# Reordering the x normalisation, context loads and routing rank sums around expert 0's first block

A Trainium2 kernel in raw Bass, reviewed for correctness before it was run.

## The reference

~~~python
import numpy as np
import jax
import jax.numpy as jnp
def _softmax(x, axis=-1):
    return jax.nn.softmax(x, axis=axis)
def _gelu(x):
    return jax.nn.gelu(x, approximate=True)
def _silu(x):
    return jax.nn.silu(x)
def _sigmoid(x):
    return jax.nn.sigmoid(x)
def _layernorm(x, axis=-1, eps=1e-05):
    m = jnp.mean(x, axis=axis, keepdims=True)
    v = jnp.var(x, axis=axis, keepdims=True)
    return (x - m) / jnp.sqrt(v + eps)
def _scatter_add(tgt, idx, src, axis=0):
    return tgt.at[idx].add(src)
def _segment_sum(src, seg, n):
    return jax.ops.segment_sum(src, seg, n)
kernel_name = 'mk_flamingo_gated_d1_seqx_r4_17a505'
def setup_inputs(seed: int=0):
    np.random.seed(seed)
    _w = jnp.asarray
    def _rec_inputs():
        import jax
        import jax.numpy as jnp
        _rk = jax.random.key(seed)
        x = 7.22e-05 + 1 * jax.random.normal(jax.random.fold_in(_rk, 1), (8, 112, 256), jnp.float32)
        _lenS = 112 - jax.random.randint(jax.random.fold_in(_rk, 7), (8,), 0, max(1, 112 // 4) + 1, jnp.int32)
        _lenS2 = 375 - jax.random.randint(jax.random.fold_in(_rk, 8), (8,), 0, max(1, 375 // 4) + 1, jnp.int32)
        _ctx_1024P = jax.random.normal(jax.random.fold_in(_rk, 11), (8, 16, 256), jnp.float32)
        _ctx_1024c = jax.random.dirichlet(jax.random.fold_in(_rk, 511), 0.3 * jnp.ones((16,), jnp.float32), (8, 375))
        _ctx_1024t = jnp.einsum('bsk,bkd->bsd', _ctx_1024c, _ctx_1024P)
        _ctx_1024t = _ctx_1024t * jax.lax.rsqrt(jnp.mean(jnp.square(_ctx_1024t)) + 1e-12) * 0.953939
        ctx_1024 = -4.77421e-07 + 0.031248 * (_ctx_1024t + 0.3 * jax.random.normal(jax.random.fold_in(_rk, 611), (8, 375, 256), jnp.float32))
        _g = jax.random.normal(jax.random.fold_in(_rk, 9001), (2, 1), jnp.float32)
        _g = jnp.sign(_g) * jnp.maximum(jnp.abs(_g), 1.0) + (_g == 0) * 1.0
        g_xattn = _g[0]
        g_ffn = _g[1]
        return (x, ctx_1024, g_xattn, g_ffn)
    x, ctx_1024, g_xattn, g_ffn = _rec_inputs()
    def _L0_xattn_setup():
        import jax, jax.numpy as jnp
        import numpy as np
        E, T, H, F = (8, 256, 256, 1024)
        key = jax.random.key(seed)
        k1, k2, k3 = jax.random.split(key, 3)
        x = jax.random.normal(k1, (E, T, H), dtype=jnp.float32)
        w1 = jax.random.normal(k2, (E, F, H), dtype=jnp.float32) * (1.0 / np.sqrt(H))
        w2 = jax.random.normal(k3, (E, F, H), dtype=jnp.float32) * (1.0 / np.sqrt(F))
        return {'x': x, 'w1': w1, 'w2': w2}
    _L0_xattn_all = _L0_xattn_setup()
    _L0_xattn_in = {k: v for k, v in _L0_xattn_all.items() if k in ()}
    del _L0_xattn_all
    def _L0_ffn_setup():
        import jax, jax.numpy as jnp
        import numpy as np
        B, S, D, H, E = (4, 512, 256, 1024, 8)
        key = jax.random.key(seed)
        ks = jax.random.split(key, 8)
        s_d = 1.0 / np.sqrt(D)
        s_h = 1.0 / np.sqrt(H)
        return {'x': jax.random.normal(ks[0], (B, S, D), dtype=jnp.float32), 'gate_w': jax.random.uniform(ks[1], (E, D), jnp.float32, -s_d, s_d), 'gate_b': jax.random.uniform(ks[2], (E,), jnp.float32, -s_d, s_d), 'w1': jax.random.uniform(ks[3], (E, H, D), jnp.float32, -s_d, s_d), 'b1': jax.random.uniform(ks[4], (E, H), jnp.float32, -s_d, s_d), 'w2': jax.random.uniform(ks[5], (E, D, H), jnp.float32, -s_h, s_h), 'b2': jax.random.uniform(ks[6], (E, D), jnp.float32, -s_h, s_h)}
    _L0_ffn_all = _L0_ffn_setup()
    _L0_ffn_in = {k: v for k, v in _L0_ffn_all.items() if k in ('gate_w', 'gate_b', 'w1', 'b1', 'w2', 'b2')}
    del _L0_ffn_all
    return {'x': x, 'ctx_1024': ctx_1024, 'g_xattn': g_xattn, 'g_ffn': g_ffn, 'L0_ffn_gate_w': _L0_ffn_in['gate_w'], 'L0_ffn_gate_b': _L0_ffn_in['gate_b'], 'L0_ffn_w1': _L0_ffn_in['w1'], 'L0_ffn_b1': _L0_ffn_in['b1'], 'L0_ffn_w2': _L0_ffn_in['w2'], 'L0_ffn_b2': _L0_ffn_in['b2']}
def reference(x, ctx_1024, g_xattn, g_ffn, L0_ffn_gate_w, L0_ffn_gate_b, L0_ffn_w1, L0_ffn_b1, L0_ffn_w2, L0_ffn_b2):
    import jax
    import jax.numpy as jnp
    def _L0_xattn_ref(x, w1, w2):
        import jax, jax.numpy as jnp
        import numpy as np
        E, T, H, F = (8, 256, 256, 1024)
        h = jnp.einsum('eth,efh->etf', x, w1)
        g = jax.nn.gelu(h, approximate=True)
        out = jnp.einsum('etf,efh->eth', g, w2)
        return out
    def _L0_ffn_ref(x, gate_w, gate_b, w1, b1, w2, b2):
        import jax, jax.numpy as jnp
        import numpy as np
        B, S, D, H, E = (4, 512, 256, 1024, 8)
        b, s, d = x.shape
        xf = x.reshape(-1, d)
        logits = xf @ gate_w.T + gate_b
        top1 = jnp.argmax(logits, axis=-1)
        out = jnp.zeros_like(xf)
        n_experts = w1.shape[0]
        for e in range(n_experts):
            h = jax.nn.relu(xf @ w1[e].T + b1[e])
            y = h @ w2[e].T + b2[e]
            out = out + jnp.where((top1 == e)[:, None], y, jnp.zeros((), y.dtype))
        return out.reshape(b, s, d)
    x = x + jnp.tanh(g_xattn[0]) * _L0_xattn_ref(_layernorm(x, axis=-1), ctx_1024, ctx_1024)
    x = x + jnp.tanh(g_ffn[0]) * _L0_ffn_ref(_layernorm(x, axis=-1), L0_ffn_gate_w, L0_ffn_gate_b, L0_ffn_w1, L0_ffn_b1, L0_ffn_w2, L0_ffn_b2)
    return x
_drawn_inputs = setup_inputs
def setup_inputs(seed=0):
    import zlib
    import numpy as np
    out = dict(_drawn_inputs(seed))
    spreads = {}
    factors = {'L0_ffn_b1': 5.832, 'L0_ffn_b2': 4.603}
    for name, (base, spread) in spreads.items():
        noise = np.random.default_rng([zlib.crc32(name.encode()), seed]).standard_normal(out[name].shape)
        drawn = base * np.exp(spread * noise) if base else spread * noise
        out[name] = jnp.asarray(drawn.astype(out[name].dtype))
    for name, factor in factors.items():
        out[name] = (out[name] * factor).astype(out[name].dtype)
    return out
~~~

## The kernel before

This version passed the check below.

Parts that the change does not touch are left out, as marked.

~~~python
from contextlib import ExitStack
import concourse.bass as bass
from concourse import mybir
P = 128
ALU = mybir.AluOpType
ACT = mybir.ActivationFunctionType
AX_X = mybir.AxisListType.X
F32 = mybir.dt.float32
BF16 = mybir.dt.bfloat16
I32 = mybir.dt.int32
U32 = mybir.dt.uint32
EPS = 1e-5
B, S, D = 8, 112, 256
CTX = 375
E, H = 8, 1024
TOKENS = B * S
KD, KH = D // P, H // P
CC, CR = 3, CTX // 3
DL = D + E
CW = KD * CTX + CC * DL
ROW = D + 4
MEAN, VAR, RSTD, VEPS, X0 = 0, 1, 2, 3, 4
RAW = X0 + D
SL = S + E
CHUNKS = TOKENS // P
WARM = 6
AHEAD = 4
EARLY = 3
BLOCKS = E + 1
MAX_OVER = CHUNKS - 1
SLOTS = CHUNKS * E
SMALL = KD * E + E + E * KH + 2
LEAST = -3.4e38
NOWHERE = 65536.0
def gated_cross_attention_moe(nc, x, ctx, small, w1t, w2t, b2, out):
    x2_dram = nc.dram_tensor("x2_rows", (TOKENS, ROW), F32, kind="Internal").ap()
    with ExitStack() as stack:
        def sb(name, shape, dt=F32):
            return stack.enter_context(nc.sbuf_tensor(name, shape, dt))
        def ps(name, shape):
            return stack.enter_context(nc.psum_tensor(name, shape, F32))
        def sem(name):
            return stack.enter_context(nc.semaphore(name))
        w1 = sb("w1", [P, E, KD * H])
        w2 = sb("w2", [P, E, KH * D])
        b2b = sb("b2b", [P, E * D])
        smalls = sb("smalls", [P, SMALL])
        gw, gb = smalls[:, 0:KD * E], smalls[:, KD * E:(KD + 1) * E]
        b1, gates = smalls[:, (KD + 1) * E:SMALL - 2], smalls[:, SMALL - 2:SMALL]
        tg = sb("tg", [P, 2])
        region = sb("region", [P, B * CW])
        cxs = region[:, :].rearrange("p (b n) -> p b n", b=B)
        cxT, cx = cxs[:, :, 0:KD * CTX], cxs[:, :, KD * CTX:CW]
        hid = region[:, 0:2 * H].rearrange("p (q n) -> p q n", q=2)
        hidT = region[:, 2 * H:4 * H].rearrange("p (q k n) -> p q k n", q=2, k=KH)
        xg = region[:, 4 * H:4 * H + (BLOCKS + 2) * ROW].rearrange("p (j n) -> p j n", j=BLOCKS + 2)
        xgn = region[:, 7 * H:7 * H + 2 * D].rearrange("p (q n) -> p q n", q=2)
        xgT = region[:, 7 * H + 2 * D:7 * H + 4 * D].rearrange("p (q n) -> p q n", q=2)
        xn2 = w2[:, E - 1, 0:EARLY * D].rearrange("p (b n) -> p b n", b=EARLY)
        gel = w1[:, E - 1, 0:2 * CC * S].rearrange("p (q n) -> p q n", q=2)
        pick_x = w1[:, E - 1, H:H + EARLY * P].rearrange("p (b n) -> p b n", b=EARLY)
        xn = w1[:, E - 2, 0:B * D].rearrange("p (b n) -> p b n", b=B)
        x2 = sb("x2", [P, B, ROW + E])
# ... lines 64 to 90 left out
        rank = sb("rank", [P, B])
        is_e0 = sb("is_e0", [P, EARLY])
        mask_e0 = sb("mask_e0", [1, EARLY, E])
        room = sb("room", [1, 1])
        shift = sb("shift", [1, EARLY, E], BF16)
        cnt_shift = sb("cnt_shift", [1, E], BF16)
        rank_i = sb("rank_i", [P, B], I32)
# ... lines 98 to 121 left out
        banks = [ps(f"bank{i}", [P, 512]) for i in range(8)]
        xnT_ps, xg0_ps, rk_ps = (banks[i] for i in (0, 2, 7))
        at_ps = banks[3:5]
        gm_ps = banks[7]
        sc_ps = [banks[1], banks[5]]
        tok0_ps, tok_ps = banks[0], banks[1]
        cnt_ps = tok_ps[:, 2 * SLOTS:2 * SLOTS + E]
        h_ps = banks[0:2]
        hT_ps = banks[2:6]
        y_ps, xgT_ps = banks[6], banks[7]
        y_over_ps = banks[7]
        def ranks(b):
            return banks[6] if b == B - 1 else rk_ps
        x_in = [sem("x_in0"), sem("x_in1"), sem("x_in2"), sem("x_in4")]
        small_in, b2_in = sem("small_in"), sem("b2_in")
        cxT_in = [sem("cxT_in0"), sem("cxT_in1")]
        cx_in = [sem(f"cx_in{b}") for b in range(B)]
        w1_in = [sem(f"w1_in{e}") for e in range(E)]
        w2_in = [sem(f"w2_in{e}") for e in range(E)]
        pool_step = sem("pool_step")
        ident_ok, gmean_ok, consts_ok = sem("ident_ok"), sem("gmean_ok"), sem("consts_ok")
        tg_ok, veps_ok = sem("tg_ok"), sem("veps_ok")
        s1_ok, stats_ok, rstd_ok, xn_ok = sem("s1_ok"), sem("stats_ok"), sem("rstd_ok"), sem("xn_ok")
        xnT_done, xnT_ok = sem("xnT_done"), sem("xnT_ok")
        sc_done, gel_ok = sem("sc_done"), sem("gel_ok")
        at_done, x2_ok = sem("at_done"), sem("x2_ok")
        s2_ok, stats2_ok, rstd2_ok, xn2_ok = sem("s2_ok"), sem("stats2_ok"), sem("rstd2_ok"), sem("xn2_ok")
        gm_done, gwc_ok = sem("gm_done"), sem("gwc_ok")
        cg_ok, lg_done, xl_ok = sem("cg_ok"), sem("lg_done"), sem("xl_ok")
        x2_stored = sem("x2_stored")
        dve_step = sem("dve_step")
        lg_ok, mx_ok, cand_ok = sem("lg_ok"), sem("mx_ok"), sem("cand_ok")
        first_ok, oh_ok, is_e0_ok, empty0_ok = sem("first_ok"), sem("oh_ok"), sem("is_e0_ok"), sem("empty0_ok")
        rk_done, rank_read, rank_ok = sem("rk_done"), sem("rank_read"), sem("rank_ok")
        pick_x_ok, picks0_ok, placed = sem("pick_x_ok"), sem("picks0_ok"), sem("placed")
        pick_last_ok, place_last_ok, cnt_done = sem("pick_last_ok"), sem("place_last_ok"), sem("cnt_done")
        room_ok, shift_ok, cnt_shift_ok = sem("room_ok"), sem("shift_ok"), sem("cnt_shift_ok")
        tok0_done, rows0_ok, to_rows0_ok = sem("tok0_done"), sem("rows0_ok"), sem("to_rows0_ok")
        picks_ok, tok_done, tok_read = sem("picks_ok"), sem("tok_done"), sem("tok_read")
        rows_ok, ctrl_ok = sem("rows_ok"), sem("ctrl_ok")
# ... lines 162 to 164 left out
        late_in = sem("late_in")
        over_in = [sem("over_in0"), sem("over_in1")]
        over_idx = sem("over_idx")
        xgn_ok, xgT_done, xgT_ok = sem("xgn_ok"), sem("xgT_done"), sem("xgT_ok")
        h_done = sem("h_done")
        h0_ok, h1_ok = sem("h0_ok"), sem("h1_ok")
        hT_done = sem("hT_done")
        hTa_ok, hTd_ok = sem("hTa_ok"), sem("hTd_ok")
        y_done, base_ok, o_ok = sem("y_done"), sem("base_ok"), sem("o_ok")
        out_done = [sem("out_done0"), sem("out_done1")]
        block = stack.enter_context(nc.Block())
        @block.sync
        def _(sp):
            def load_context(b):
                sp.dma_start(cxs[:, b, :], ctx[b]).then_inc(cx_in[b], 16)
            def load_expert(e):
                sp.dma_start(w1[:, e, :], w1t[e]).then_inc(w1_in[e], 16)
                sp.dma_start(w2[:, e, :], w2t[e]).then_inc(w2_in[e], 16)
            def load_x(b, n):
                return sp.dma_start(x2[0:S, b:b + n, X0:RAW], x[b * S:(b + n) * S].rearrange("(b p) d -> p b d", p=S))
            load_x(0, 1).then_inc(x_in[0], 16)
            load_x(1, 1).then_inc(x_in[1], 16)
            for b in range(2):
                sp.dma_start(cxT[:, b, :], ctx[b, :, 0:KD * CTX]).then_inc(cxT_in[b], 16)
            load_x(2, 2).then_inc(x_in[2], 16)
            for b in range(2):
                sp.dma_start(cx[:, b, :], ctx[b, :, KD * CTX:CW]).then_inc(cx_in[b], 16)
            load_context(2)
            load_x(4, 4).then_inc(x_in[3], 16)
            for b in range(3, B):
                load_context(b)
            load_expert(0)
            sp.dma_start(b2b[:], b2.partition_broadcast(P)).then_inc(b2_in, 16)
            load_expert(1)
            sp.dma_start(w1[:, 2, :], w1t[2]).then_inc(w1_in[2], 16)
            sp.wait_ge(xnT_done, B)
            sp.wait_ge(xgT_done, 1)
            sp.wait_ge(first_in[1], 16)
            sp.wait_ge(xg_in[0], 16)
            sp.dma_start(w2[:, 2, :], w2t[2]).then_inc(w2_in[2], 16)
            for e in range(3, E):
                load_expert(e)
        @block.gpsimd
        def _(pool):
            pool.memset(ident[:], 0.0).then_inc(pool_step, 1)
# ... lines 210 to 219 left out
            pool.iota(iota_r[:], [[1, P]], base=0, channel_multiplier=0,
                      allow_small_or_imprecise_dtypes=True).then_inc(consts_ok, 1)
            pool.iota(iota_e[:], [[-1, E]], base=E, channel_multiplier=0,
                      allow_small_or_imprecise_dtypes=True).then_inc(consts_ok, 1)
            pool.iota(iota_k[:], [[P, SLOTS]], base=-P * E, channel_multiplier=0,
                      allow_small_or_imprecise_dtypes=True).then_inc(consts_ok, 1)
            pool.iota(iota_b[:], [[1, B]], base=0, channel_multiplier=0,
                      allow_small_or_imprecise_dtypes=True).then_inc(consts_ok, 1)
            pool.iota(iota_j[:], [[1, MAX_OVER]], base=0, channel_multiplier=0,
                      allow_small_or_imprecise_dtypes=True).then_inc(consts_ok, 1)
            pool.iota(idw[:, :, 0], [[0, B]], base=1, channel_multiplier=1,
                      allow_small_or_imprecise_dtypes=True).then_inc(consts_ok, 1)
            pool.iota(idw[:, :, 1], [[S, B]], base=0, channel_multiplier=0,
                      allow_small_or_imprecise_dtypes=True).then_inc(consts_ok, 1)
            pool.iota(row_1[:], [[0, 1]], base=1, channel_multiplier=1,
                      allow_small_or_imprecise_dtypes=True).then_inc(consts_ok, 1)
            pool.memset(upto[:], 1.0).then_inc(pool_step, 1)
            pool.wait_ge(pool_step, 5)
# ... lines 238 to 243 left out
            def inverse_std(v):
# ... lines 245 to 247 left out
                return pool.tensor_tensor(v[:, 2:3], v[:, 3:4], power[0:S, :], ALU.pow)
            def of_x(b):
                pool.wait_ge(stats_ok, b + 1)
                inverse_std(mv[0:S, b, :]).then_inc(rstd_ok, 1)
            def of_x2(b):
                pool.wait_ge(stats2_ok, b + 1)
                inverse_std(x2[0:S, b, MEAN:X0]).then_inc(rstd2_ok, 1)
            def pick(b, group):
                pool.wait_ge(rank_ok, group)
                pool.tensor_scalar(pick_r0[0:S, b, :], iota_r[0:S, :], rank[0:S, b:b + 1], None,
                                   ALU.is_equal).then_inc(picks0_ok, 1)
            def place():
                n = B - 1
                pool.wait_ge(oh_ok, 5)
                pool.tensor_tensor(pick_e0[0:S, 0:n, :, :], oh[0:S, 0:n, :].unsqueeze(2).to_broadcast([S, n, 2, E]),
                                   idw[0:S, 0:n, :].unsqueeze(3).to_broadcast([S, n, 2, E]), ALU.mult).then_inc(placed, 1)
            for b in range(AHEAD):
                of_x(b)
            for b in range(B - 1):
                of_x2(b)
                if b < 2:
                    of_x(2 * b + 4)
                    of_x(2 * b + 5)
                if b == 4:
                    for c in range(EARLY):
                        pick(c, 1)
            for b in range(3, 6):
                pick(b, 2)
            of_x2(B - 1)
            place()
            pick(6, 3)
            def gather(to, idx):
                return pool.indirect_dma_start(
                    out=to, out_offset=None, in_=x2_dram, in_offset=bass.IndirectOffsetOnAxis(ap=idx, axis=0),
                    bounds_check=TOKENS - 1, oob_is_err=False)
            def scatter(rows, idx):
                return pool.indirect_dma_start(
                    out=out, out_offset=bass.IndirectOffsetOnAxis(ap=idx, axis=0), in_=rows, in_offset=None,
                    bounds_check=TOKENS - 1, oob_is_err=False)
            pool.wait_ge(x2_stored, 16 * B)
            pool.wait_ge(rows0_ok, 1)
            for e in (1, 2, 0, *range(3, E)):
                if e >= 4:
                    pool.wait_ge(xg_in[e % 2], 16 * (e // 2 - 1))
                landed = first_in[e] if e < 2 else xg_in[e % 2]
                gather(xg[:, e, :], from_row0[:, e:e + 1]).then_inc(landed, 16)
            pool.wait_ge(rows_ok, 1)
# ... lines 295 to 308 left out
            for j in range(BLOCKS):
                pool.wait_ge(o_ok, j + 1)
                rows = to_row0[:, j:j + 1] if j < E else to_row[:, E:E + 1]
                scatter(xg[:, j, X0:ROW], rows).then_inc(out_done[0], 16)
            def over_scatter(m):
# ... lines 314 to 327 left out
        def _(act):
# ... lines 329 to 340 left out
            def gelu(b):
# ... lines 342 to 345 left out
                act.activation(gel[0:CR, b % 2, :].rearrange("p (c n) -> p c n", c=CC), scored[:, :, 0:S],
                               ACT.Gelu_apprx_tanh).then_inc(gel_ok, 1)
                act.wait_ge(cx_in[b], 16)
                act.activation(cx[0:CR, b, :].rearrange("p (c n) -> p c n", c=CC)[:, :, D:DL], scored[:, :, S:SL],
                               ACT.Copy).then_inc(cg_ok, 1)
            def store_x2(b):
                act.wait_ge(rstd2_ok, b + 1)
                act.dma_start(x2_dram[b * S:(b + 1) * S, :], x2[0:S, b, 0:ROW]).then_inc(x2_stored, 16)
            def expert_0():
                act.wait_ge(is_e0_ok, 1)
                for b in range(EARLY):
                    act.wait_ge(picks0_ok, b + 1)
                    act.activation(pick_x[0:S, b, :], pick_r0[0:S, b, :], ACT.Copy,
                                   scale=is_e0[0:S, b:b + 1]).then_inc(pick_x_ok, 1)
# ... lines 360 to 375 left out
            store_x2(B - 1)
            def relu(j, q, e, later=True, pairs=(0, 2)):
                if later:
                    act.wait_ge(y_done, j - 1)
                for k in pairs:
                    act.wait_ge(hT_done, 4 * j + k + 1)
                    for r in range(2):
                        act.activation(hidT[:, q, 2 * k + r, :], hT_ps[k][:, r * P:(r + 1) * P], ACT.Relu,
                                       bias=b1[:, bass.ds(e * KH + 2 * k + r, 1)]).then_inc((hTa_ok, hTd_ok)[k % 2], 1)
            relu(0, 0, 0, later=False, pairs=range(4))
            xgT_copy(1, 1)
# ... lines 387 to 415 left out
        def _(dve):
            def stats_x(b):
                dve.wait_ge(x_in[b if b < 2 else 2 + b // 4], 16)
                if b >= 1:
                    dve.wait_ge(stats_ok, b)
                dve.bn_stats(stats[0:S, :], x2[0:S, b, X0:RAW]).then_inc(s1_ok, 1)
                dve.wait_ge(s1_ok, b + 1)
                dve.bn_aggr(mv[0:S, b, 0:2], stats[0:S, :]).then_inc(stats_ok, 1)
            def norm_x(b):
                dve.wait_ge(rstd_ok, b + 1)
                dve.tensor_scalar(xn[0:S, b, :], x2[0:S, b, X0:RAW], mv[0:S, b, 0:1], mv[0:S, b, 2:3],
# ... lines 427 to 431 left out
            def add_attention(b):
                dve.wait_ge(at_done, b + 1)
                dve.wait_ge(xl_ok, b + 1)
                dve.scalar_tensor_tensor(out=x2[0:S, b, X0:ROW + E], in0=at_ps[b % 2][0:S, 0:DL], scalar=tg[0:S, 0:1],
                                         in1=x2[0:S, b, X0:ROW + E], op0=ALU.mult, op1=ALU.add).then_inc(x2_ok, 1)
            def stats_x2(b):
                dve.wait_ge(x2_ok, b + 1)
                if b >= 1:
                    dve.wait_ge(stats2_ok, b)
# ... lines 441 to 444 left out
            def residual(b):
                add_attention(b)
                stats_x2(b)
                join_x2(b)
            def norm_x2(b):
                dve.wait_ge(rstd2_ok, b + 1)
                dve.tensor_scalar(xn2[0:S, b, :], x2[0:S, b, X0:RAW], x2[0:S, b, MEAN:MEAN + 1],
# ... lines 452 to 468 left out
            def one_hot(b, n, group):
                dve.wait_ge(first_ok, group)
                dve.tensor_tensor(oh[0:S, b:b + n], iota_e[0:S, :].unsqueeze(1).to_broadcast([S, n, E]),
                                  first[0:S, b:b + n].unsqueeze(2).to_broadcast([S, n, E]),
                                  ALU.is_equal).then_inc(oh_ok, 1)
            def is_expert_0():
                dve.wait_ge(first_ok, 1)
                dve.tensor_scalar(is_e0[0:S, :], first[0:S, 0:EARLY], float(E), None,
                                  ALU.is_equal).then_inc(is_e0_ok, 1)
            def route(b, n, group):
# ... lines 479 to 483 left out
            def skip_room():
                dve.wait_ge(rk_done, 1)
                dve.tensor_scalar(room[:], rk_ps[0:1, B * E:B * E + 1], -1.0, float(P), ALU.mult,
                                  ALU.add).then_inc(room_ok, 1)
# ... lines 488 to 490 left out
                dve.scalar_tensor_tensor(out=cnt_shift[:], in0=mask_e0[:, 0, :], scalar=-float(P), in1=shift[:, 0, :],
                                         op0=ALU.mult, op1=ALU.add).then_inc(cnt_shift_ok, 1)
            def own_count(b, n, group):
                dve.wait_ge(rk_done, group)
                dve.tensor_tensor(rk[0:S, b:b + n], rk_ps[0:S, b * E:(b + n) * E].rearrange("p (b e) -> p b e", b=n),
                                  oh[0:S, b:b + n], ALU.mult).then_inc(rank_read, 1)
            def rank_of(b, n, group):
                dve.wait_ge(rank_read, group)
                dve.tensor_reduce(rank[0:S, b:b + n], rk[0:S, b:b + n], AX_X, ALU.add).then_inc(rank_ok, 1)
            def rank_one(b, group):
                dve.wait_ge(rk_done, group)
                dve.tensor_tensor_reduce(out=rk[0:S, b, :], in0=ranks(b)[0:S, b * E:(b + 1) * E], in1=oh[0:S, b, :],
                                         scale=1.0, scalar=0.0, op0=ALU.mult, op1=ALU.add,
                                         accum_out=rank[0:S, b:b + 1]).then_inc(rank_ok, 1)
            def place_last():
                dve.wait_ge(oh_ok, 6)
                dve.tensor_tensor(pick_e0[0:S, B - 1, :, :], oh[0:S, B - 1, :].unsqueeze(1).to_broadcast([S, 2, E]),
                                  idw[0:S, B - 1, :].unsqueeze(2).to_broadcast([S, 2, E]), ALU.mult).then_inc(place_last_ok, 1)
            def pick_last():
                dve.wait_ge(rank_ok, 4)
                dve.tensor_scalar(pick_r0[0:S, B - 1, :], iota_r[0:S, :], rank[0:S, B - 1:B], None,
                                  ALU.is_equal).then_inc(pick_last_ok, 1)
            stats_x(0)
            stats_x(1)
            dve.wait_ge(gm_done, 1)
            for q in range(2):
                dve.tensor_tensor(xnT[:, q, :].rearrange("p (k n) -> p k n", k=KD)[:, :, S:SL],
                                  gw.rearrange("p (k e) -> p k e", k=KD),
                                  gm_ps[:, 0:E].unsqueeze(1).to_broadcast([P, KD, E]), ALU.subtract).then_inc(gwc_ok, 1)
            norm_x(0)
            norm_x(1)
            stats_x(2)
            stats_x(3)
            norm_x(2)
            norm_x(3)
            dve.wait_ge(tg_ok, 1)
            dve.wait_ge(consts_ok, 11)
            x_logits(0)
            for b in range(B):
                add_attention(b)
                stats_x2(b)
                join_x2(b)
                if b + 1 < B:
                    x_logits(b + 1)
                if b < 2:
                    stats_x(2 * b + 4)
                    stats_x(2 * b + 5)
                if b < EARLY:
                    norm_x2(b)
                if b < 2:
                    norm_x(2 * b + 4)
                    norm_x(2 * b + 5)
                if b == 3:
                    route(0, 3, 1)
                    is_expert_0()
                if b == 4:
                    skip_room()
                    own_count(0, 3, 1)
                    rank_of(0, 3, 1)
                    route(3, 1, 2)
                if b == 5:
                    route(4, 1, 3)
                    route(5, 1, 4)
                if b == 6:
                    own_count(3, 3, 2)
                    rank_of(3, 3, 2)
            route(6, 1, 5)
            route(7, 1, 6)
            place_last()
            rank_one(6, 3)
            rank_one(7, 4)
            pick_last()
            dve.wait_ge(tok0_done, 1)
            dve.tensor_scalar(from_row0[:], tok0_ps[:, 0:E], -1.0, 0.0, ALU.add, ALU.max).then_inc(rows0_ok, 1)
            dve.tensor_scalar(empty0[:], tok0_ps[:, 0:E], 0.0, NOWHERE, ALU.is_equal, ALU.mult).then_inc(empty0_ok, 1)
            dve.wait_ge(empty0_ok, 1)
            dve.scalar_tensor_tensor(out=to_row0[:], in0=tok0_ps[:, 0:E], scalar=-1.0, in1=empty0[:], op0=ALU.add,
                                     op1=ALU.add).then_inc(to_rows0_ok, 1)
            steps = [0]
            def step(instruction):
                instruction.then_inc(dve_step, 1)
                steps[0] += 1
                dve.wait_ge(dve_step, steps[0])
# ... lines 574 to 612 left out
            def over_table():
# ... lines 614 to 620 left out
                dve.scalar_tensor_tensor(out=to_row[:], in0=id1[:], scalar=-1.0, in1=empty[:], op0=ALU.add,
                                         op1=ALU.add).then_inc(rows_ok, 1)
            def norm_block(j, q, rows, later=True):
                if later:
                    dve.wait_ge(xgT_done, j - 1)
                dve.tensor_scalar(xgn[:, q, :], rows[:, X0:ROW], rows[:, MEAN:MEAN + 1], rows[:, RSTD:RSTD + 1],
                                  ALU.subtract, ALU.mult).then_inc(xgn_ok, 1)
            def relu_pair(j, q, e, k):
                dve.wait_ge(hT_done, 4 * j + k + 1)
                for r in range(2):
                    dve.tensor_scalar(hidT[:, q, 2 * k + r, :], hT_ps[k][:, r * P:(r + 1) * P],
                                      b1[:, bass.ds(e * KH + 2 * k + r, 1)], 0.0, ALU.add,
                                      ALU.max).then_inc(hTd_ok, 1)
            def relu(j, q, e):
# ... lines 635 to 646 left out
            dve.wait_ge(first_in[1], 16)
            norm_block(1, 1, xg[:, 1, :], later=False)
            dve.wait_ge(xg_in[0], 16)
            norm_block(2, 0, xg[:, 2, :], later=False)
            over_picks()
            for k in (1, 3):
# ... lines 653 to 709 left out
                        with dve.If(n_over > m):
                            with dve.If(n_over > m + 1):
                                next_over(m, q, t + 2)
                            end_over(m, q)
        @block.tensor
        def _(pe):
            def turn_xn(b):
                pe.wait_ge(xn_ok, b + 1)
                if b >= 1:
                    pe.wait_ge(xnT_ok, b)
                for k in range(KD):
                    mm = pe.transpose(xnT_ps[:, k * S:(k + 1) * S], xn[0:S, b, k * P:(k + 1) * P], ident[0:S, 0:S])
                mm.then_inc(xnT_done, 1)
            def scores(b):
                pe.wait_ge(xnT_ok, b + 1)
                pe.wait_ge(cxT_in[b] if b < 2 else cx_in[b], 16)
                if b >= 2:
                    pe.wait_ge(cg_ok, b - 1)
                for c in range(CC):
                    for k in range(KD):
                        mm = pe.matmul(sc_ps[b % 2][0:CR, c * SL:(c + 1) * SL],
                                       cxT[:, b, k * CTX + c * CR:k * CTX + (c + 1) * CR],
                                       xnT[:, b % 2, k * SL:(k + 1) * SL], start=(k == 0), stop=(k == KD - 1))
                mm.then_inc(sc_done, 1)
            def x_logits(b):
                if b >= 2:
                    pe.wait_ge(x2_ok, b - 1)
                for k in range(KD):
                    mm = pe.matmul(at_ps[b % 2][0:S, DL:DL + E], xnT[:, b % 2, k * SL:k * SL + S],
                                   xnT[:, b % 2, k * SL + S:(k + 1) * SL], start=(k == 0), stop=(k == KD - 1))
                mm.then_inc(lg_done, 1)
            def attend(b):
                pe.wait_ge(gel_ok, b + 1)
                pe.wait_ge(cg_ok, b + 1)
                pe.wait_ge(xl_ok, b + 1)
                for c in range(CC):
                    mm = pe.matmul(at_ps[b % 2][0:S, 0:DL], gel[0:CR, b % 2, c * S:(c + 1) * S],
                                   cx[0:CR, b, c * DL:(c + 1) * DL], start=(c == 0), stop=(c == CC - 1))
                mm.then_inc(at_done, 1)
            flat = oh[0:S].rearrange("p b e -> p (b e)")
            def same_batch(b, n, **flags):
                return pe.matmul(ranks(b)[0:S, b * E:(b + n) * E], tri[0:S, :], flat[:, b * E:(b + n) * E], **flags)
            def batches_before(b, n, back, **flags):
                to = max(b, back)
                return pe.matmul(ranks(b)[0:S, to * E:(b + n) * E], ones[0:S, 0:S],
                                 flat[:, (to - back) * E:(b + n - back) * E], **flags)
            def past_room(b, n):
                pe.wait_ge(shift_ok, 1)
                pe.matmul(ranks(b)[0:S, b * E:(b + n) * E], ones[0:1, 0:S],
                          shift[:].rearrange("p b e -> p (b e)")[:, 0:n * E], start=False, stop=False)
            def rank_sums(b, n):
                same_batch(b, n, start=True, stop=False)
                if b >= EARLY:
                    past_room(b, n)
                for back in range(1, b + n):
                    mm = batches_before(b, n, back, start=False, stop=(back == b + n - 1))
                mm.then_inc(rk_done, 1)
            def first_block(b):
                for k in range(KD):
                    mm = pe.matmul(xg0_ps[:, k * P:(k + 1) * P], xn2[0:S, b, k * P:(k + 1) * P], pick_x[0:S, b, :],
                                   start=(b == 0 and k == 0), stop=(b == EARLY - 1 and k == KD - 1))
                return mm
            def tokens(b):
                for n in range(2):
                    mm = pe.matmul(tok0_ps[:, 0:E], pick_r0[0:S, b, :], pick_e0[0:S, b, n, :],
                                   start=(b == 0 and n == 0), stop=(b == B - 1 and n == 1))
                return mm
            def turn_block(j, q):
                pe.wait_ge(xgn_ok, j)
                for k in range(KD):
                    mm = pe.transpose(xgT_ps[:, k * P:(k + 1) * P], xgn[:, q, k * P:(k + 1) * P], ident[:])
                mm.then_inc(xgT_done, 1)
            def up(j, parts=range(KH)):
                e = j % E
                pe.wait_ge(xgT_ok, j + 1)
                pe.wait_ge(w1_in[e], 16)
                for part in parts:
# ... lines 787 to 793 left out
                    if part % 2 == 1:
                        mm.then_inc(hT_done, 1)
            def down(j, q, e, parts=range(KH), y=y_ps):
                for part in parts:
                    pe.wait_ge((hTa_ok, hTd_ok)[part // 2 % 2], 4 * j + part // 4 * 2 + part % 2 + 1)
                    mm = pe.matmul(y[:, 0:D], hidT[:, q, part, :], w2[:, e, part * D:(part + 1) * D],
                                   start=(part == 0), stop=(part == KH - 1))
                if part == KH - 1:
                    mm.then_inc(y_done, 1)
            def keep_warm(n):
                for _ in range(n):
                    pe.matmul(sc_ps[1][:, 0:P], ident[:], ident[:], start=True, stop=True)
            pe.wait_ge(ident_ok, 1)
            keep_warm(WARM)
            pe.wait_ge(gmean_ok, 1)
            pe.wait_ge(small_in, 16)
            for k in range(KD):
                mm = pe.matmul(gm_ps[:, 0:E], g_mean[:], gw[:, k * E:(k + 1) * E], start=(k == 0), stop=(k == KD - 1))
            mm.then_inc(gm_done, 1)
            keep_warm(3)
            turn_xn(0)
            keep_warm(1)
            turn_xn(1)
            pe.wait_ge(gwc_ok, 2)
            scores(0)
            x_logits(0)
            for b in range(B):
                if b + 1 < B:
                    scores(b + 1)
                    x_logits(b + 1)
                if b + 2 < B:
                    turn_xn(b + 2)
                if b == 4:
                    pe.wait_ge(consts_ok, 11)
                    pe.wait_ge(oh_ok, 1)
                    for c in range(EARLY):
                        pe.matmul(rk_ps[0:1, B * E:(B + 1) * E], ones[0:S, 0:1], oh[0:S, c, :], start=(c == 0),
                                  stop=(c == EARLY - 1))
                    rank_sums(0, 3)
                attend(b)
                if b == 6:
                    pe.wait_ge(oh_ok, 4)
                    rank_sums(3, 3)
            for b in range(EARLY):
                pe.wait_ge(pick_x_ok, b + 1)
                mm = first_block(b)
            mm.then_inc(xgT_done, 1)
            up(0, (0, 1))
            pe.wait_ge(oh_ok, 5)
            rank_sums(6, 1)
            pe.wait_ge(x2_ok, B)
            up(0, (2, 3))
            pe.wait_ge(oh_ok, 6)
            rank_sums(7, 1)
            up(0, (4,))
            pe.wait_ge(placed, 1)
            for b in range(B):
                if b < B - 1:
                    pe.wait_ge(picks0_ok, b + 1)
                else:
                    pe.wait_ge(pick_last_ok, 1)
                    pe.wait_ge(place_last_ok, 1)
                mm = tokens(b)
            mm.then_inc(tok0_done, 1)
            pe.wait_ge(cnt_shift_ok, 1)
            for b in range(B):
                pe.matmul(cnt_ps, ones[0:S, :], oh[0:S, b, :], start=(b == 0), stop=False)
            pe.matmul(cnt_ps, ones[0:1, :], cnt_shift[:], start=False, stop=True).then_inc(cnt_done, 1)
            up(0, (5, 6, 7))
            pe.wait_ge(w2_in[0], 16)
            down(0, 0, 0, range(0, KH - 2))
            turn_block(1, 1)
            down(0, 0, 0, range(KH - 2, KH))
            up(1, range(0, KH - 2))
            turn_block(2, 0)
            up(1, range(KH - 2, KH))
            up(2, range(0, KH // 2))
            pe.wait_ge(picks_ok, 1)
            for b in range(B):
                mm = pe.matmul(tok_ps[:, 0:2 * SLOTS], pick_r[0:S, b, :], pick_k[0:S, b, :],
                               start=(b == 0), stop=(b == B - 1))
            mm.then_inc(tok_done, 1)
            up(2, range(KH // 2, KH))
            for e in range(1, E - 1):
                if e >= 2:
                    up(e + 1)
                turn_block(e + 2, e % 2)
                pe.wait_ge(w2_in[e], 16)
                pe.wait_ge(o_ok, e)
                down(e, e % 2, e)
            def up_over(m, q, e, later=True):
                pe.wait_ge(xgT_ok, BLOCKS + m + 1)
                for n, read in enumerate((h0_ok, h1_ok)):
# ... lines 887 to 893 left out
            def turn_hidden(m, q):
# ... lines 895 to 897 left out
                pe.wait_ge(hTd_ok, 4 * (BLOCKS + m))
                for k in range(KH // 2):
                    for r in range(2):
                        mm = pe.transpose(hT_ps[k][:, r * P:(r + 1) * P],
# ... lines 902 to 904 left out
            n_over = pe.value_load(ctrl[0:1, 2 * MAX_OVER:2 * MAX_OVER + 1], min_val=0, max_val=MAX_OVER)
            up(E)
            with pe.If(n_over > 0):
                turn_block(BLOCKS, 1)
# ... lines 909 to 911 left out
            with pe.If(n_over > 0):
                pe.wait_ge(cnt_read, 1)
                pe.wait_ge(tok_read, 1)
                up_over(0, 1, pe.value_load(ctrl[0:1, 0:1], min_val=0, max_val=E - 1), later=False)
            down(E, 0, 0, range(0, KH // 2), y_over_ps)
            with pe.If(n_over > 0):
                turn_hidden(0, 1)
            down(E, 0, 0, range(KH // 2, KH), y_over_ps)
            def next_over(m, q):
                turn_block(BLOCKS + m + 1, 1 - q)
# ... lines 922 to 941 left out
def kernel(x, ctx_1024, g_xattn, g_ffn, L0_ffn_gate_w, L0_ffn_gate_b, L0_ffn_w1, L0_ffn_b1, L0_ffn_w2, L0_ffn_b2):
# ... lines 943 to 945 left out
    arrays = {
        "x": np.ascontiguousarray(x).reshape(TOKENS, D),
        "ctx": np.ascontiguousarray(np.concatenate([
            np.asarray(ctx_1024).transpose(0, 2, 1).reshape(B, KD, P, CTX).transpose(0, 2, 1, 3).reshape(B, P, KD * CTX),
            np.pad(np.asarray(ctx_1024).reshape(B, CC, CR, D).transpose(0, 2, 1, 3),
                   ((0, 0), (0, P - CR), (0, 0), (0, DL - D))).reshape(B, P, CC * DL)], axis=2)),
        "small": np.ascontiguousarray(np.concatenate([
            np.asarray(L0_ffn_gate_w).reshape(E, KD, P).transpose(2, 1, 0).reshape(P, KD * E),
            np.tile(np.asarray(L0_ffn_gate_b), (P, 1)),
            np.asarray(L0_ffn_b1).reshape(E, KH, P).transpose(2, 0, 1).reshape(P, E * KH),
            np.tile(np.asarray(g_xattn), (P, 1)), np.tile(np.asarray(g_ffn), (P, 1))], axis=1)),
        "w1t": np.ascontiguousarray(
            np.asarray(L0_ffn_w1).reshape(E, H, KD, P).transpose(0, 3, 2, 1)).reshape(E, P, KD * H),
        "w2t": np.ascontiguousarray(
            np.asarray(L0_ffn_w2).reshape(E, D, KH, P).transpose(0, 3, 2, 1)).reshape(E, P, KH * D),
        "b2": np.ascontiguousarray(L0_ffn_b2).reshape(E * D),
    }
    nc = bacc.Bacc("TRN2", target_bir_lowering=False, num_devices=1)
    args = [nc.dram_tensor(f"in_{n}", a.shape, mybir.dt.from_np(a.dtype), kind="ExternalInput").ap()
            for n, a in arrays.items()]
    out = nc.dram_tensor("out_rows", (TOKENS, D), F32, kind="ExternalOutput").ap()
# ... lines 967 to 970 left out
~~~

## The change

The change shortens the path from the attention phase into the mixture-of-experts phase. Batch 2's context arrives in two pieces so that its scores can start earlier, and the statistics of x and the normalisation of batches 0 to 5 run ahead of the residual loop. Rank sums for batches 3 to 5 move off the attention loop to sit behind expert 0's first block. The last batch's rank sum is split so that everything except its own term is accumulated before its one-hot is ready, and most of expert 0's up projection follows the token table.

~~~diff
--- before.py
+++ after.py
@@ -22,9 +22,9 @@
 MEAN, VAR, RSTD, VEPS, X0 = 0, 1, 2, 3, 4
 RAW = X0 + D
 SL = S + E
 CHUNKS = TOKENS // P
-WARM = 6
+WARM = 4
 AHEAD = 4
 EARLY = 3
 BLOCKS = E + 1
 MAX_OVER = CHUNKS - 1
@@ -133,9 +133,9 @@
         def ranks(b):
             return banks[6] if b == B - 1 else rk_ps
         x_in = [sem("x_in0"), sem("x_in1"), sem("x_in2"), sem("x_in4")]
         small_in, b2_in = sem("small_in"), sem("b2_in")
-        cxT_in = [sem("cxT_in0"), sem("cxT_in1")]
+        cxT_in = [sem("cxT_in0"), sem("cxT_in1"), sem("cxT_in2")]
         cx_in = [sem(f"cx_in{b}") for b in range(B)]
         w1_in = [sem(f"w1_in{e}") for e in range(E)]
         w2_in = [sem(f"w2_in{e}") for e in range(E)]
         pool_step = sem("pool_step")
@@ -176,22 +176,27 @@
         @block.sync
         def _(sp):
             def load_context(b):
                 sp.dma_start(cxs[:, b, :], ctx[b]).then_inc(cx_in[b], 16)
+            def load_context_T(b):
+                sp.dma_start(cxT[:, b, :], ctx[b, :, 0:KD * CTX]).then_inc(cxT_in[b], 16)
+            def load_context_rows(b):
+                sp.dma_start(cx[:, b, :], ctx[b, :, KD * CTX:CW]).then_inc(cx_in[b], 16)
             def load_expert(e):
                 sp.dma_start(w1[:, e, :], w1t[e]).then_inc(w1_in[e], 16)
                 sp.dma_start(w2[:, e, :], w2t[e]).then_inc(w2_in[e], 16)
             def load_x(b, n):
                 return sp.dma_start(x2[0:S, b:b + n, X0:RAW], x[b * S:(b + n) * S].rearrange("(b p) d -> p b d", p=S))
             load_x(0, 1).then_inc(x_in[0], 16)
             load_x(1, 1).then_inc(x_in[1], 16)
-            for b in range(2):
-                sp.dma_start(cxT[:, b, :], ctx[b, :, 0:KD * CTX]).then_inc(cxT_in[b], 16)
+            load_context_T(0)
+            load_context_T(1)
             load_x(2, 2).then_inc(x_in[2], 16)
-            for b in range(2):
-                sp.dma_start(cx[:, b, :], ctx[b, :, KD * CTX:CW]).then_inc(cx_in[b], 16)
-            load_context(2)
             load_x(4, 4).then_inc(x_in[3], 16)
+            load_context_rows(0)
+            load_context_T(2)
+            load_context_rows(1)
+            load_context_rows(2)
             for b in range(3, B):
                 load_context(b)
             load_expert(0)
             sp.dma_start(b2b[:], b2.partition_broadcast(P)).then_inc(b2_in, 16)
@@ -260,15 +265,12 @@
                 n = B - 1
                 pool.wait_ge(oh_ok, 5)
                 pool.tensor_tensor(pick_e0[0:S, 0:n, :, :], oh[0:S, 0:n, :].unsqueeze(2).to_broadcast([S, n, 2, E]),
                                    idw[0:S, 0:n, :].unsqueeze(3).to_broadcast([S, n, 2, E]), ALU.mult).then_inc(placed, 1)
-            for b in range(AHEAD):
+            for b in range(B):
                 of_x(b)
             for b in range(B - 1):
                 of_x2(b)
-                if b < 2:
-                    of_x(2 * b + 4)
-                    of_x(2 * b + 5)
                 if b == 4:
                     for c in range(EARLY):
                         pick(c, 1)
             for b in range(3, 6):
@@ -518,29 +520,30 @@
                                   gw.rearrange("p (k e) -> p k e", k=KD),
                                   gm_ps[:, 0:E].unsqueeze(1).to_broadcast([P, KD, E]), ALU.subtract).then_inc(gwc_ok, 1)
             norm_x(0)
             norm_x(1)
-            stats_x(2)
-            stats_x(3)
+            for b in range(2, 6):
+                stats_x(b)
             norm_x(2)
             norm_x(3)
             dve.wait_ge(tg_ok, 1)
             dve.wait_ge(consts_ok, 11)
             x_logits(0)
+            stats_x(6)
+            stats_x(7)
+            norm_x(4)
+            norm_x(5)
             for b in range(B):
                 add_attention(b)
                 stats_x2(b)
                 join_x2(b)
                 if b + 1 < B:
                     x_logits(b + 1)
-                if b < 2:
-                    stats_x(2 * b + 4)
-                    stats_x(2 * b + 5)
-                if b < EARLY:
-                    norm_x2(b)
-                if b < 2:
-                    norm_x(2 * b + 4)
-                    norm_x(2 * b + 5)
+                if b == 0:
+                    norm_x(6)
+                    norm_x(7)
+                if 1 <= b <= EARLY:
+                    norm_x2(b - 1)
                 if b == 3:
                     route(0, 3, 1)
                     is_expert_0()
                 if b == 4:
@@ -549,13 +552,13 @@
                     rank_of(0, 3, 1)
                     route(3, 1, 2)
                 if b == 5:
                     route(4, 1, 3)
+                if b == 6:
                     route(5, 1, 4)
-                if b == 6:
-                    own_count(3, 3, 2)
-                    rank_of(3, 3, 2)
             route(6, 1, 5)
+            own_count(3, 3, 2)
+            rank_of(3, 3, 2)
             route(7, 1, 6)
             place_last()
             rank_one(6, 3)
             rank_one(7, 4)
@@ -721,9 +724,9 @@
                     mm = pe.transpose(xnT_ps[:, k * S:(k + 1) * S], xn[0:S, b, k * P:(k + 1) * P], ident[0:S, 0:S])
                 mm.then_inc(xnT_done, 1)
             def scores(b):
                 pe.wait_ge(xnT_ok, b + 1)
-                pe.wait_ge(cxT_in[b] if b < 2 else cx_in[b], 16)
+                pe.wait_ge(cxT_in[b] if b < 3 else cx_in[b], 16)
                 if b >= 2:
                     pe.wait_ge(cg_ok, b - 1)
                 for c in range(CC):
                     for k in range(KD):
@@ -763,8 +766,14 @@
                     past_room(b, n)
                 for back in range(1, b + n):
                     mm = batches_before(b, n, back, start=False, stop=(back == b + n - 1))
                 mm.then_inc(rk_done, 1)
+            def rank_sums_before_last():
+                for back in range(1, B):
+                    batches_before(B - 1, 1, back, start=(back == 1), stop=False)
+                past_room(B - 1, 1)
+            def rank_sums_last():
+                same_batch(B - 1, 1, start=False, stop=True).then_inc(rk_done, 1)
             def first_block(b):
                 for k in range(KD):
                     mm = pe.matmul(xg0_ps[:, k * P:(k + 1) * P], xn2[0:S, b, k * P:(k + 1) * P], pick_x[0:S, b, :],
                                    start=(b == 0 and k == 0), stop=(b == EARLY - 1 and k == KD - 1))
@@ -809,12 +818,13 @@
             pe.wait_ge(small_in, 16)
             for k in range(KD):
                 mm = pe.matmul(gm_ps[:, 0:E], g_mean[:], gw[:, k * E:(k + 1) * E], start=(k == 0), stop=(k == KD - 1))
             mm.then_inc(gm_done, 1)
-            keep_warm(3)
+            keep_warm(4)
             turn_xn(0)
+            keep_warm(2)
+            turn_xn(1)
             keep_warm(1)
-            turn_xn(1)
             pe.wait_ge(gwc_ok, 2)
             scores(0)
             x_logits(0)
             for b in range(B):
@@ -822,45 +832,41 @@
                     scores(b + 1)
                     x_logits(b + 1)
                 if b + 2 < B:
                     turn_xn(b + 2)
+                attend(b)
                 if b == 4:
                     pe.wait_ge(consts_ok, 11)
                     pe.wait_ge(oh_ok, 1)
                     for c in range(EARLY):
                         pe.matmul(rk_ps[0:1, B * E:(B + 1) * E], ones[0:S, 0:1], oh[0:S, c, :], start=(c == 0),
                                   stop=(c == EARLY - 1))
                     rank_sums(0, 3)
-                attend(b)
-                if b == 6:
-                    pe.wait_ge(oh_ok, 4)
-                    rank_sums(3, 3)
             for b in range(EARLY):
                 pe.wait_ge(pick_x_ok, b + 1)
                 mm = first_block(b)
             mm.then_inc(xgT_done, 1)
-            up(0, (0, 1))
+            pe.wait_ge(oh_ok, 4)
+            rank_sums(3, 3)
+            up(0, (0,))
             pe.wait_ge(oh_ok, 5)
             rank_sums(6, 1)
-            pe.wait_ge(x2_ok, B)
-            up(0, (2, 3))
+            rank_sums_before_last()
+            up(0, (1,))
             pe.wait_ge(oh_ok, 6)
-            rank_sums(7, 1)
-            up(0, (4,))
+            rank_sums_last()
             pe.wait_ge(placed, 1)
-            for b in range(B):
-                if b < B - 1:
-                    pe.wait_ge(picks0_ok, b + 1)
-                else:
-                    pe.wait_ge(pick_last_ok, 1)
-                    pe.wait_ge(place_last_ok, 1)
-                mm = tokens(b)
-            mm.then_inc(tok0_done, 1)
+            for b in range(B - 1):
+                pe.wait_ge(picks0_ok, b + 1)
+                tokens(b)
+            pe.wait_ge(pick_last_ok, 1)
+            pe.wait_ge(place_last_ok, 1)
+            tokens(B - 1).then_inc(tok0_done, 1)
             pe.wait_ge(cnt_shift_ok, 1)
             for b in range(B):
                 pe.matmul(cnt_ps, ones[0:S, :], oh[0:S, b, :], start=(b == 0), stop=False)
             pe.matmul(cnt_ps, ones[0:1, :], cnt_shift[:], start=False, stop=True).then_inc(cnt_done, 1)
-            up(0, (5, 6, 7))
+            up(0, range(2, KH))
             pe.wait_ge(w2_in[0], 16)
             down(0, 0, 0, range(0, KH - 2))
             turn_block(1, 1)
             down(0, 0, 0, range(KH - 2, KH))
~~~

## The check

The check is the build for the chip, then a run in the instruction-level simulator with its race detector on. The run must end, and the outputs must be finite and agree with the reference within bounds. The ways it can end:

A. it passes
B. a data race: two accesses to the same memory (SBUF, PSUM or DRAM) that nothing orders, a PSUM bank conflict among them
C. a semaphore race: a wait that different increments can meet, or an increment or clear that is not ordered with a wait and can change what the wait sees
D. deadlock or hang: instructions wait on each other for ever, whether the build finds the cycle, the simulator stops, or the run times out
E. NaN or inf turns up in an output or on the way
F. wrong values: finite, but they differ from the reference by more than the check allows
G. a read of memory that was never written or still holds another tile's data, or an access out of bounds
H. the build refuses the kernel: no space, an operand or instruction that the hardware rules do not allow, or a check of the builder such as low-precision accumulation
I. the chip stops the program with an error

## The review, before the run

**Context loads.** `cxT_in[2]` and `cx_in[2]` each receive one DMA of 16. `scores(2)` waits for the first. The gelu code waits for the second before it writes `cx[..., D:DL]`, and `attend` waits `cg_ok`. The two loads cover disjoint columns. Safe.

**x statistics and normalisation.** Pool now runs `of_x(0..7)` first, which needs `stats_ok` 8. DVE reaches `stats_x(7)` after `x_logits(0)`, which needs nothing of batches 6 and 7. There is no cycle. `norm_x(6)` reads x2 batch 6 long before `add_attention(6)` changes it.

**Removed `pe.wait_ge(x2_ok, B)`.** Banks 3 and 4 are `at_ps` and also hold hidden parts 2 to 5. Only parts 0 and 1 (bank 2) now run before `oh_ok` 6. DVE raises `oh_ok` 6 after `stats_x2(7)` has waited for `x2_ok` 8, so the last read of `at_ps` is ordered. Safe.

**Split last rank sum.** Bank 6 opens with `start=(back == 1)`, adds backs 2 to 7 and `past_room`, and closes with `same_batch(..., start=False, stop=True)`. `up(0, (1,))` in between writes bank 2, so it clears no bits of that group. The early part reads `oh` of batches 0 to 6, which `oh_ok` 5 covers. Safe.

**Deadlock.** `pick(3..5, 2)` needs `rank_ok` 2, which needs `rk_done` 2, which now comes after `first_block`. That needs `pick_x_ok` 3, fed by group 1 picks. `of_x2(7)` follows those picks, and `route(7,1,6)` follows `rank_of(3,3,2)`. The `expert_0()` call is not shown, but `relu(0, ...)` depends on it, so it must precede the shown `store_x2(B - 1)`. No cycle found.

**Counts.** `oh_ok` reaches 6, `rk_done` 4, `rank_ok` 4 and `picks0_ok` 7. All match their waits.

**Bank 7, the routing ranks (least trust).** `ranks(b)` is `rk_ps`, bank 7, for every batch but the last. The PE order is now:

- `rank_sums(3, 3)`, raising `rk_done` to 2
- `up(0, (0,))`
- `pe.wait_ge(oh_ok, 5)`
- `rank_sums(6, 1)`

The DVE order is now `route(6, 1, 5)`, raising `oh_ok` to 5, then `own_count(3, 3, 2)`, `rank_of(3, 3, 2)` and `route(7, 1, 6)`.

`own_count(3,3,2)` reads `rk_ps[0:S, 24:48]` once `rk_done` is 2. `rank_sums(6,1)` writes `rk_ps[0:S, 48:56]` once `oh_ok` is 5. The increment that releases PE is issued before the DVE read, so it says nothing about that read. PE does not wait for `rank_read` 2 or `rank_ok` 2 anywhere before the write. `past_room` waits only for `shift_ok`, which was raised at b == 4.

The columns are disjoint, but both accesses cover partitions 0 to 111 of one 2 KiB bank. The Trainium skill's PSUM page says a TensorE write and a VectorE access to the same bank and quadrant at once collide even at disjoint columns. If PE is already waiting on `oh_ok`, the two start almost together.

In the earlier order `own_count(3,3,2)` and `rank_of(3,3,2)` ran at b == 6, ahead of `route(6,1,5)`. `oh_ok` 5 therefore implied that the bank had been read. Moving them behind `route(6,1,5)` loses that edge.

The rest of the kernel is guarded by bank. `attend` waits `xl_ok` although `x_logits` reads other columns, and batch 7's ranks live in bank 6, away from `rank_one(6, 3)`.

**Other bank 7 and bank 6 uses.** `rank_sums(3,3)` after `oh_ok` 4 follows the group 1 reads at b == 4. Bank 6 is reused by `down` only after `pick_last_ok`. Both safe.

**Numerics and initialisation.** The sums are the same in another order, on one-hot counts. No new unwritten read was found.

Chances: A 0.14, B 0.76, C 0.02, D 0.03, E 0.01, F 0.02, G 0.01, H 0.01, I 0.00.

Forecast: B

## The result

The version failed with a data race.

~~~text
PsumBankConflict: PSUM bank conflict (core 0): PE WRITE(bank7) and the earlier DVE READ(bank7) both use PSUM bank 7, partitions 0-31, and nothing orders them: the earlier instruction is DVE instruction #97 and engine PE is only synchronized with DVE instructions through #96. Two engines may not access one 2048-byte PSUM bank within the same 32-partition quadrant at the same time, reads included and whether or not their bytes overlap (here partitions 0-111 on DVE and 0-111 on PE): the bank is one single-ported RAM per partition and the hardware does not arbitrate. On trn2 the NEFF runs to completion and NRT reports TRAINIUM_NC_ERROR_TYPE_PSUM_COLLISION (NRT_EXEC_COMPLETED_WITH_ERR, code 1004), a colliding read can return corrupted data and a colliding Activation or DVE write is mostly dropped; measured for every pairing of a PE write, an Activation read or write and a DVE read or write in one block, clean across quadrants and across banks. Order the two with a semaphore wait, or put them on different banks. (neuron-cc's scheduler fences such pairs, in a pass concourse does not run; Tile serializes the accesses to each PSUM bank.)
Prior Instruction I-1184 : DVE TensorTensor wait:S[rk_done]>=2 out=[dt.float32@rk_set+24:[[64, 112], [1, 24]]] in=[dt.float32@bank7_set+24:[[512, 112], [1, 24]], dt.bfloat16@oh_set+24:[[64, 112], [1, 24]]] op=AluOpType.mult  update:S[rank_read]++1
Current Instruction I-2095 :  PE Matmult wait:S[oh_ok]>=5 out=[dt.float32@bank7_set+48:[[512, 112], [1, 8]]] in=[dt.bfloat16@oh_set+48:[[64, 112], [1, 8]], dt.bfloat16@tri_set:[[112, 112], [1, 112]]] start_tensor_calc=True stop_tensor_calc=False tile_size=(128, 128) tile_position=(0, 0) 
~~~

## The repair

A later version passed the same check. Against the failing version:

~~~diff
--- before.py
+++ after.py
@@ -125,19 +125,19 @@
         gm_ps = banks[7]
         sc_ps = [banks[1], banks[5]]
         tok0_ps, tok_ps = banks[0], banks[1]
         cnt_ps = tok_ps[:, 2 * SLOTS:2 * SLOTS + E]
         h_ps = banks[0:2]
         hT_ps = banks[2:6]
         y_ps, xgT_ps = banks[6], banks[7]
         y_over_ps = banks[7]
         def ranks(b):
-            return banks[6] if b == B - 1 else rk_ps
+            return {B - 2: banks[1], B - 1: banks[6]}.get(b, rk_ps)
         x_in = [sem("x_in0"), sem("x_in1"), sem("x_in2"), sem("x_in4")]
         small_in, b2_in = sem("small_in"), sem("b2_in")
         cxT_in = [sem("cxT_in0"), sem("cxT_in1"), sem("cxT_in2")]
         cx_in = [sem(f"cx_in{b}") for b in range(B)]
         w1_in = [sem(f"w1_in{e}") for e in range(E)]
         w2_in = [sem(f"w2_in{e}") for e in range(E)]
         pool_step = sem("pool_step")
         ident_ok, gmean_ok, consts_ok = sem("ident_ok"), sem("gmean_ok"), sem("consts_ok")
         tg_ok, veps_ok = sem("tg_ok"), sem("veps_ok")
~~~

## Why

**The fault.** `ranks(b)` returns `rk_ps`, which is bank 7, for every batch except the last. Two accesses to that bank lose their order in this change.

- DVE reads it in `own_count(3, 3, 2)`. The columns are 24 to 47, since b * E = 24 and n * E = 24. The tool prints `in=[dt.float32@bank7_set+24:[[512, 112], [1, 24]]`, with `wait:S[rk_done]>=2`.
- PE writes it in `same_batch(6, 1, start=True, stop=False)`, the first matmul of `rank_sums(6, 1)`. The columns are 48 to 55. The tool prints `out=[dt.float32@bank7_set+48:[[512, 112], [1, 8]]]`, with `wait:S[oh_ok]>=5`.

**The lost edge.** The calls of `route` count through groups 1 to 6, so `oh_ok` reaches 5 from `route(6, 1, 5)`.

Before the change, DVE ran `own_count(3, 3, 2)` and `rank_of(3, 3, 2)` at b == 6, ahead of `route(6, 1, 5)`. `rank_of` also waits for `rank_read` to reach 2. The fifth increment of `oh_ok` therefore came after the bank had been read, and PE's `pe.wait_ge(oh_ok, 5)` covered the read without naming it.

The change puts the two calls behind `route(6, 1, 5)`. The increment that frees PE now precedes the read. In code order PE does `rank_sums(3, 3)`, `up(0, (0,))`, `pe.wait_ge(oh_ok, 5)` and `rank_sums(6, 1)`, with no wait on `rank_read` or `rank_ok` among them. The tool says the same: the read is DVE instruction #97, and PE "is only synchronized with DVE instructions through #96". Number 96 is presumably the one-hot of `route(6, 1, 5)`. The body of `route` is left out, so that is inferred.

The columns are disjoint, so no byte is overwritten. The conflict comes from both accesses covering partitions 0 to 111 of one bank.

**The repair.** One line does the work:

`return {B - 2: banks[1], B - 1: banks[6]}.get(b, rk_ps)`

Batch 6's rank sum and its reader `rank_one(6, 3)` both go through `ranks(6)`, so both move to bank 1. PE's write and DVE's read of bank 7 no longer meet. The two still run without an order between them, and need none. This is a cure, since the shared resource itself is gone.

Bank 1 is free for it:

- It is `sc_ps[0]`, last filled by `scores(6)`. The later `attend(6)` waits `cg_ok` 7, after ACT's last read.
- Its next writers are the `cnt_ps` matmuls. They follow `pe.wait_ge(pick_last_ok, 1)`, and DVE raises that after `rank_one(6, 3)`.
- Between `rank_sums(6, 1)` and those matmuls PE writes banks 6 and 0, and for `up(0, (1,))` the hidden bank that `hT_ps[0]` names, bank 2.

The next PE write to bank 7 is `turn_block(1, 1)`. It waits for `xgn_ok`, which DVE raises well after `own_count(3, 3, 2)`.

The repair diff has no other changed line. The context split, the early statistics, the split last rank sum and the removed `x2_ok` wait all stay, and that version passed. They have nothing to do with this fault.

**Another repair, not run.** A `pe.wait_ge(rank_read, 2)` before `rank_sums(6, 1)` would restore the order. It closes no visible cycle, because `rk_done` 2 is raised earlier on PE. It would make PE wait where the chosen repair does not.

**Not settled.** The message proves the missing order. It does not show that the accesses overlapped in time, or that the checked outputs would have been wrong.

## On a chip

The fault can show there, when the two accesses overlap in time. The Trainium skill's PSUM page reports that a TensorE write and a VectorE read of one bank and quadrant raise an error even at disjoint columns, with status 1004 after a complete run, and that the read can return wrong data; here that could corrupt the ranks of batches 3 to 5. How often the overlap would occur in this kernel is not shown.

## The review in hindsight

The forecast, the letter and the pair of instructions were right. The deciding step was to set the two engines' new orders side by side and ask which DVE instruction raises `oh_ok` to 5: "The increment that releases PE is issued before the DVE read, so it says nothing about that read." It then compared this with the earlier order, where `oh_ok` 5 "implied that the bank had been read", and found the edge that the move removed.

It also did not let disjoint columns close the question, and checked the partitions and the bank instead. The tool's message confirms the columns, the partitions 0 to 111 and both waits.

The other suspicions it closed are supported by the later pass, since the repair alters only the bank of batch 6. One phrase concerns timing that the message does not measure: that the two accesses "start almost together" if PE is already waiting. The verdict did not need it.

## What to carry to other kernels

When an instruction is moved past a semaphore increment on its own engine, list what other engines' waits on that increment were silently covering, and check each access that has moved to the far side. For PSUM, compare by bank and 32-partition quadrant, reads included, because disjoint columns do not separate two engines. If an unordered pair shares a bank and quadrant, add a wait, or move one side to another bank and check it there against every earlier and later access and against any accumulation group still open in that bank.
